# A change to a kernel

A Trainium2 kernel in raw Bass. Each change is traced through the code before it is run; then its result is given, and at the end why.

## The inputs

The reference program's inputs, by name, type and shape:

~~~text
L0_attn_inputs: float32 [4, 1024, 128]
L0_attn_nu_log: float32 [128]
L0_attn_theta_log: float32 [128]
L0_attn_B_re: float32 [128, 128]
L0_attn_B_im: float32 [128, 128]
L0_attn_C_re: float32 [128, 128]
L0_attn_C_im: float32 [128, 128]
L0_attn_D: float32 [128]
L0_attn_gamma_log: float32 [128]
L0_ffn_router_w: float32 [8, 128]
L0_ffn_router_b: float32 [8]
L0_ffn_w1: float32 [8, 1024, 128]
L0_ffn_b1: float32 [8, 1024]
L0_ffn_w2: float32 [8, 128, 512]
L0_ffn_b2: float32 [8, 128]
~~~

## The kernel

This version passes the check below. Parts that the changes do not touch are left out, as marked.

~~~python
from contextlib import ExitStack
import concourse.bass as bass
from concourse import mybir
FP32 = mybir.dt.float32
FP16 = mybir.dt.float16
I32 = mybir.dt.int32
ACT = mybir.ActivationFunctionType
ALU = mybir.AluOpType
AX = mybir.AxisListType.X
P = 128
BATCH, SEQ = 4, 1024
TOK = BATCH * SEQ
GT = SEQ // P
NE, HID, TOPK = 8, 512, 2
HB = HID // P
SLOT = 256
NTILE = TOPK * TOK // SLOT + NE - 1
REG = TOK + SLOT
ROWW = P + 2
WS = 16.0
OUTSIDE = 1 << 20
BIG = 3.0e38
TWO_PI = 6.283185307179586
PI = 3.14159274
LOG2_E, LN2_HIGH, LN2_LOW = 1.4426950408889634, 0.693359375, -2.12194440e-4
TWO_PI_PARTS = (6.28125, 0.0019350051879882812, 3.0199159819e-7)
EPS = 1e-5
BUFS = 2
STEP = 4
PEEL = 6
H0, H1 = 1, 1 + (NTILE - PEEL) // STEP
REST = PEEL + (H1 - H0) * STEP
HALF = SEQ // 2
def macaron_block(nc, x, nu_log, theta_log, b_re, b_im, c_re_t, c_im_t, d_vec, gamma_log,
                  router_t, router_b, w1_t, b1_t, w2_t, b2, out):
    ctx = ExitStack()
    with ctx:
        def sb(name, shape, dt=FP32):
            return ctx.enter_context(nc.sbuf_tensor(name, shape, dt))
        def sem(name):
            return ctx.enter_context(nc.semaphore(name))
        rows_dram = [nc.dram_tensor(f"rows{f}", [NE * REG + SLOT, ROWW], FP32, kind="Internal").ap() for f in range(2)]
        y_dram = [nc.dram_tensor(f"y{f}", [TOPK * TOK, P], FP32, kind="Internal").ap() for f in range(2)]
        xres = sb("xres", [P, BATCH, GT, P])
        yin = sb("yin", [P, 2, TOPK, GT, P])
# ... lines 46 to 53 left out
        ident = sb("ident", [P, P])
        ident16 = sb("ident16", [P, P], FP16)
        before = sb("before", [P, P], FP16)
        ones16 = sb("ones16", [P, P], FP16)
        w1h = sb("w1h", [P, NE * 2 * HID], FP16)
        w1l = sb("w1l", [P, NE * 2 * HID], FP16)
        w2h = sb("w2h", [P, NE * HB * P], FP16)
        w2l = sb("w2l", [P, NE * HB * P], FP16)
        wst = sb("wst", [P, 2, 2 * HID + HB * P])
        b1g = sb("b1g", [P, NE, 2 * HB])
        bias = sb("bias", [P, BUFS, 2 * HB])
        b2b = sb("b2b", [P, NE * P])
        rwt = sb("rwt", [P, NE])
        rbb = sb("rbb", [P, NE])
        eps_c = sb("eps_c", [P, 1])
# ... lines 69 to 85 left out
        slotf = sb("slotf", [P, GT, NE])
# ... lines 87 to 91 left out
        upto = sb("upto", [P, NE])
# ... lines 93 to 97 left out
        tex_i = sb("tex_i", [P, 2, NTILE], I32)
        pad_i = sb("pad_i", [P, 2, NE], I32)
        padrow = sb("padrow", [P, 2, ROWW])
        xt = sb("xt", [P, STEP, 2, ROWW])
        meta = sb("meta", [P, STEP, 2, 2])
        dest = sb("dest", [P, STEP, 2], I32)
        weight = sb("weight", [P, STEP, 2])
        xt_t = sb("xt_t", [P, BUFS, 2, SLOT], FP16)
        gate = sb("gate", [P, HB, SLOT])
        act = sb("act", [P, HB, SLOT])
        ysum = sb("ysum", [P, STEP, 2, P])
        yout = sb("yout", [P, STEP, 2, P])
        bst = sb("bst", [P, 2, P])
        bt = sb("bt", [P, 2, P])
# ... lines 112 to 120 left out
        ex_i = sb("ex_i", [P, 2, 4], I32)
        ctab = sb("ctab", [P, SEQ])
        stab = sb("stab", [P, SEQ])
        ge_hi, ge_lo = [b[:, :, :].rearrange("p j s -> p (j s)")[:, 0:NTILE * NE].rearrange("p (t e) -> p t e", e=NE)
                        for b in (gate, act)]
        rot = [half[:, 2 * i:2 * i + 2, :].rearrange("p j s -> p (j s)") for half in (gate, act) for i in range(2)]
        yre, yim = wst[:, 0, 0:SEQ], wst[:, 1, 0:SEQ]
        prod = sb("prod", [P, 4, SEQ])
        acth, actl = [prod[:, i, :].bitcast(FP16).rearrange("p (b j s) -> p b j s", b=BUFS, j=HB) for i in range(2)]
        bank = [ctx.enter_context(nc.psum_tensor(f"bank{i}", [P, 512], FP32)) for i in range(8)]
        up_ps, y_ps, t_ps = bank[0:4], bank[4:6], bank[6:8]
# ... lines 132 to 136 left out
        s_small = sem("s_small")
        s_w = [sem(f"s_w{i}") for i in range(2)]
        s_pool = sem("s_pool")
        s_const = sem("s_const")
        s_wh = sem("s_wh")
        s_wl = sem("s_wl")
        s_b1u = sem("s_b1u")
# ... lines 144 to 149 left out
        s_hi = sem("s_hi")
        s_low = sem("s_low")
        s_ypair = sem("s_ypair")
        s_row = sem("s_row")
        s_logit = sem("s_logit")
        s_lg = sem("s_lg")
        s_dif = sem("s_dif")
# ... lines 157 to 160 left out
        s_sent = sem("s_sent")
# ... lines 162 to 165 left out
        s_xt = [sem(f"s_xt{i}") for i in range(STEP)]
        s_t = sem("s_t")
        s_xtt = sem("s_xtt")
        s_meta = sem("s_meta")
        s_dest = sem("s_dest")
        s_bias = sem("s_bias")
        s_up = [sem(f"s_up{j}") for j in range(HB)]
        s_gate = [sem(f"s_gate{j}") for j in range(HB)]
        s_act = [sem(f"s_act{j}") for j in range(HB)]
        s_acth = [sem(f"s_acth{i}") for i in range(2)]
        s_actl = [sem(f"s_actl{i}") for i in range(2)]
        s_down = sem("s_down")
        s_ysum = sem("s_ysum")
        s_yout = sem("s_yout")
        s_ygo = sem("s_ygo")
        s_ysent = [sem(f"s_ysent{i}") for i in range(STEP)]
        s_yin = [sem(f"s_yin{i}") for i in range(2)]
        s_x1 = sem("s_x1")
        s_bsc = sem("s_bsc")
# ... lines 185 to 197 left out
        def xnt_of(n):
            kind, f, g = order[n]
            return g % 2 if kind == "lru" else 2
        def sent_before(f, tile):
            count = lambda n: (n - tile % STEP + STEP - 1) // STEP
            return f * count(NTILE) + count(tile)
        def wait(eng, semaphore, value):
            if not (isinstance(value, int) and value <= 0):
                eng.wait_ge(semaphore, value)
        def expert_tiles(eng, f, tile):
            def peeled(t):
                tile(t, t, lambda u: f * NTILE + t + u, lambda u, each: each * sent_before(f, t + u))
            for t in range(PEEL):
                peeled(t)
            with eng.Fori(H0, H1) as h:
                made = {}
                def value(step, const):
                    if (step, const) not in made:
                        made[step, const] = eng.snap(h * step + const)
                    return made[step, const]
                for t in range(PEEL, PEEL + STEP):
                    tile(t, value(STEP, t - STEP), lambda u: value(STEP, f * NTILE + t + u - STEP),
                         lambda u, each: value(each, each * (sent_before(f, t + u) - 1)))
            for t in range(REST, NTILE):
                peeled(t)
        block = ctx.enter_context(nc.Block())
        @block.sync
        def _(sp):
            small = [(rwt[:, :], router_t), (rbb[:, :], router_b.partition_broadcast(P)),
                     (b1g[:, :, :], b1_t), (b2b[:, :], b2.partition_broadcast(P)),
                     (bst[:, 0, :], b_re), (bst[:, 1, :], b_im), (ct_re[:, :], c_re_t), (ct_im[:, :], c_im_t),
                     (vec[:, 0:1], nu_log), (vec[:, 1:2], theta_log), (vec[:, 3:4], d_vec), (vec[:, 2:3], gamma_log)]
            for g in range(BATCH):
                for c in range(2):
                    ts = slice(c * GT // 2, (c + 1) * GT // 2)
                    sp.dma_start(xres[:, g, ts, :], x[g].rearrange("(t p) d -> p t d", p=P)[:, ts, :])\
                        .then_inc(s_xin[g], 16)
                if g == 0:
                    for dst, src in small:
                        sp.dma_start(dst, src).then_inc(s_small, 16)
            for e in range(NE):
                if e >= 2:
                    sp.wait_ge(s_wl, 2 * (e - 1))
                sp.dma_start(wst[:, e % 2, 0:2 * HID], w1_t[:, e, :]).then_inc(s_w[e % 2], 16)
                sp.dma_start(wst[:, e % 2, 2 * HID:], w2_t[:, e, :]).then_inc(s_w[e % 2], 16)
            for f in range(2):
                sp.wait_ge(s_tab, f + 1)
                sp.wait_ge(s_sent, 16 * TOPK * BATCH * GT * (f + 1))
                for e in range(NE):
                    row0 = sp.value_load(pad_i[0:1, f, e:e + 1], min_val=0, max_val=NE * REG - SLOT)
                    sp.dma_start(rows_dram[f][bass.ds(row0, SLOT), :].rearrange("(p r) w -> p r w", r=2),
                                 padrow[:, :, :]).then_inc(s_pad, 16)
                sp.dma_start(rows_dram[f][NE * REG:NE * REG + SLOT, :].rearrange("(p r) w -> p r w", r=2),
                             padrow[:, :, :]).then_inc(s_pad, 16)
                sp.wait_ge(s_pad, 16 * (NE + 1) * (f + 1))
                def load(t, s, n, dma):
                    row0 = sp.value_load(toff_i[0:1, f, bass.ds(s, 1)], min_val=0, max_val=NE * REG)
                    wait(sp, s_t, n(1 - STEP))
                    wait(sp, s_meta, n(1 - STEP))
                    sp.dma_start(xt[:, t % STEP, :, :],
                                 rows_dram[f][bass.ds(row0, SLOT), :].rearrange("(p r) w -> p r w", r=2))\
                        .then_inc(s_xt[t % STEP], 16)
                expert_tiles(sp, f, load)
                for t in range(NTILE - STEP, NTILE):
                    sp.wait_ge(s_ysent[t % STEP], 32 * (sent_before(f, t) + 1))
                for g in range(BATCH):
                    n = f * BATCH + g
                    if n >= 2:
                        sp.wait_ge(s_x1, n - 1)
                    for k in range(TOPK):
                        sp.dma_start(yin[:, n % 2, k, :, :],
                                     y_dram[f].rearrange("(k b t p) d -> k b p t d", k=TOPK, b=BATCH, p=P)[k, g])\
                            .then_inc(s_yin[n % 2], 16)
            for g in range(BATCH):
                sp.wait_ge(s_x1, BATCH + g + 1)
                sp.dma_start(out[g].rearrange("(t p) d -> p t d", p=P), xres[:, g, :, :]).then_inc(s_out, 16)
            sp.wait_ge(s_out, 16 * BATCH)
        @block.gpsimd
        def _(pool):
            pool.memset(ident[:, :], 0.0).then_inc(s_pool, 1)
            pool.memset(before[:, :], 1.0).then_inc(s_pool, 1)
            pool.iota(rev_i[:, 0:NE], pattern=[[-1, NE]], base=NE, channel_multiplier=0).then_inc(s_pool, 1)
            pool.iota(rev_i[:, NE:2 * NE], pattern=[[REG, NE]], base=0, channel_multiplier=0).then_inc(s_pool, 1)
            pool.iota(rev_i[:, 2 * NE:], pattern=[[1, NTILE]], base=0, channel_multiplier=0).then_inc(s_pool, 1)
            pool.iota(dest_i[:, :, :, :], pattern=[[TOK, TOPK], [SEQ, BATCH], [P, GT]], base=0,
                      channel_multiplier=1).then_inc(s_pool, 1)
            pool.wait_ge(s_pool, 2)
            pool.affine_select(out=ident[:, :], in_=ident[:, :], compare_op=ALU.not_equal, fill=1.0, base=0,
                               pattern=[[-1, P]], channel_multiplier=1).then_inc(s_pool, 1)
            pool.affine_select(out=before[:, :], in_=before[:, :], compare_op=ALU.is_gt, fill=0.0, base=0,
                               pattern=[[1, P]], channel_multiplier=-1).then_inc(s_pool, 1)
            pool.memset(ones16[:, :], 1.0).then_inc(s_pool, 1)
            def send_rows(f, g):
                pool.wait_ge(s_slot, f * BATCH + g + 1)
                for k in range(TOPK):
                    for t in range(GT):
                        pool.indirect_dma_start(
                            out=rows_dram[f], out_offset=bass.IndirectOffsetOnAxis(ap=slot_i[:, k, f, g, t:t + 1], axis=0),
                            in_=rows[:, k, g, t, :], in_offset=None).then_inc(s_sent, 16)
            last_row = pool.to_reg(TOPK * TOK - 1)
            def send_y(f, t, n):
                pool.wait_ge(s_yout, n(1))
                pool.sem_inc(s_ygo, 1)
                for r in range(2):
                    pool.indirect_dma_start(
                        out=y_dram[f],
                        out_offset=bass.IndirectOffsetOnAxis(ap=dest[:, t % STEP, r:r + 1], axis=0),
                        in_=yout[:, t % STEP, r, :], in_offset=None, bounds_check=last_row,
                        oob_is_err=False).then_inc(s_ysent[t % STEP], 16)
            def pair_outputs(f, g):
                n = f * BATCH + g
                pool.wait_ge(s_yin[n % 2], 16 * TOPK * (n // 2 + 1))
                pool.tensor_tensor(yin[:, n % 2, 0, :, :], yin[:, n % 2, 0, :, :], yin[:, n % 2, 1, :, :],
                                   ALU.add).then_inc(s_ypair, 1)
            for f in range(2):
                for g in range(BATCH):
                    send_rows(f, g)
                expert_tiles(pool, f, lambda t, s, n, dma: send_y(f, t, n))
                for g in range(BATCH):
                    pair_outputs(f, g)
        @block.scalar
        def _(act_e):
            def normalise(n):
                kind, f, g = order[n]
                act_e.wait_ge(s_var, n + 1)
                nc.scalar.activation(std[:, n % 2, :], mv[:, n % 2, :, 1], ACT.Sqrt,
                                     bias=eps_c[:, 0:1]).then_inc(s_std, 1)
# ... lines 325 to 349 left out
            def exp_dif(f, g):
                q = f * BATCH + g
                act_e.wait_ge(s_dif, q + 1)
                nc.scalar.activation(edif[:, q % 2, :], dif[:, q % 2, :], ACT.Exp).then_inc(s_edif, 1)
# ... lines 354 to 361 left out
            for g in range(BATCH):
# ... lines 363 to 367 left out
                for e in (2 * g, 2 * g + 1):
                    weight_high(e)
            act_e.wait_ge(s_btr, 1)
            nc.scalar.copy(bt[:, :, :], t_ps[0][:, 0:2 * P].rearrange("p (a d) -> p a d", a=2)).then_inc(s_bt, 1)
            def gates(t, j, n):
                act_e.wait_ge(s_up[j], n(1))
                nc.scalar.activation(gate[:, j, :], up_ps[j][:, 0:SLOT], ACT.Silu, scale=1.0 / WS,
                                     bias=bias[:, t % BUFS, j:j + 1]).then_inc(s_gate[j], 1)
            def act_high(t, half, n):
                act_e.wait_ge(s_act[2 * half + 1], n(1))
                if half == 0:
                    wait(act_e, s_down, n(1 - BUFS))
                nc.scalar.copy(acth[:, t % BUFS, 2 * half:2 * half + 2, :],
                               act[:, 2 * half:2 * half + 2, :]).then_inc(s_acth[half], 1)
            def weighted(t, ready, sent):
                act_e.wait_ge(s_ysum, ready)
                wait(act_e, s_ysent[t % STEP], sent)
                for r in range(2):
                    ins = nc.scalar.mul(yout[:, t % STEP, r, :], ysum[:, t % STEP, r, :],
                                        weight[:, t % STEP, r:r + 1])
                ins.then_inc(s_yout, 1)
            def tile(t, s, n, dma):
                act_e.wait_ge(s_bias, n(1))
                gates(t, 0, n)
                if t >= 2:
                    weighted(t - 2, n(-1), dma(-2, 32))
                gates(t, 1, n)
                gates(t, 2, n)
                act_high(t, 0, n)
                gates(t, 3, n)
                act_high(t, 1, n)
            for f in range(2):
                if f > 0:
                    for n in (number["lru", 0, 0], number["lru", 0, 1]):
                        normalise(n)
                        transposed(n)
                    for g in range(BATCH):
# ... lines 405 to 413 left out
                        exp_dif(1, g)
                act_e.wait_ge(s_tab, f + 1)
                expert_tiles(act_e, f, tile)
                for t in (NTILE - 2, NTILE - 1):
                    weighted(t, f * NTILE + t + 1, 32 * sent_before(f, t))
        @block.vector
        def _(dve):
            count = [0]
            def link(ins):
                count[0] += 1
                ins.then_inc(s_chain, 1)
                dve.wait_ge(s_chain, count[0])
            V = nc.vector
            def over_e(a):
                return a.unsqueeze(2).to_broadcast([P, GT, NE])
            def over_t(a):
                return a.unsqueeze(1).to_broadcast([P, GT, NE])
# ... lines 431 to 443 left out
            def statistics(n):
                kind, f, g = order[n]
                for t in range(GT):
                    ins = V.bn_stats(bn[:, t, :], xres[:, g, t, :])
                link(ins)
                if n >= 2:
                    dve.wait_ge(s_xn, n - 1)
                for t in range(GT):
                    ins = V.bn_aggr(mv[:, n % 2, t, :], bn[:, t, :])
                ins.then_inc(s_var, 1)
                dve.wait_ge(s_std, n + 1)
                link(V.reciprocal(rstd[:, n % 2, :], std[:, n % 2, :]))
                V.scalar_tensor_tensor(shift[:, n % 2, :], mv[:, n % 2, :, 0], -1.0, rstd[:, n % 2, :],
                                       ALU.mult, ALU.mult).then_inc(s_rstd, 1)
# ... lines 458 to 485 left out
            def weights_and_slots(f, g):
                q = f * BATCH + g
                dve.wait_ge(s_edif, q + 1)
                link(V.tensor_scalar(den[:, :], edif[:, q % 2, :], 1.0, 2.0 * WS * WS, ALU.add, ALU.mult))
                link(V.reciprocal(wk[:, 0, :], den[:, :]))
                link(V.tensor_tensor(wk[:, 1, :], wk[:, 0, :], edif[:, q % 2, :], ALU.mult))
                for k in range(TOPK):
                    link(V.tensor_copy(rows[:, k, g, :, P + 1:P + 2], wk[:, k, :].unsqueeze(2)))
                dve.wait_ge(s_rank, q + 1)
                link(V.tensor_tensor(slotf[:, :, :], rank_ps[:, 0:GT * NE].rearrange("p (t e) -> p t e", e=NE),
                                     over_t(rev_f[:, NE:2 * NE]), ALU.add))
                for k, o in enumerate((oh1, oh2)):
                    link(V.tensor_tensor(tmp8[:, :, :], slotf[:, :, :], o[:, :, :], ALU.mult))
                    link(V.tensor_reduce(slot1[:, :], tmp8[:, :, :], AX, ALU.add))
                    ins = V.tensor_copy(slot_i[:, k, f, g, :], slot1[:, :])
                    if k == 0:
                        link(ins)
                ins.then_inc(s_slot, 1)
            def tile_table(f):
                dve.wait_ge(s_cnt, f + 1)
                link(V.tensor_copy(cnt[:, :], rank_ps[:, 128:128 + NE]))
                link(V.tensor_scalar(cnt_i[:, :], cnt[:, :], float(SLOT - 1), None, ALU.add))
                link(V.tensor_scalar(cnt_i[:, :], cnt_i[:, :], SLOT.bit_length() - 1, None, ALU.logical_shift_right))
                link(V.tensor_copy(ntile[:, :], cnt_i[:, :]))
                link(V.tensor_tensor_scan(upto[:, :], ones8[:, :], ntile[:, :], 0.0, ALU.mult, ALU.add))
                link(V.tensor_tensor(pad_i[:, f, :], cnt[:, :], rev_f[:, NE:2 * NE], ALU.add))
                tiles = rev_f[:, 2 * NE:]
                def grid(a):
                    return a.unsqueeze(1).to_broadcast([P, NTILE, NE])
                link(V.tensor_tensor(ge_hi[:, :, :], tiles.unsqueeze(2).to_broadcast([P, NTILE, NE]),
                                     grid(upto[:, :]), ALU.is_ge))
                link(V.tensor_reduce(tex[:, :], ge_hi[:, :, :], AX, ALU.add))
                link(V.tensor_tensor(ntile[:, :], upto[:, :], ntile[:, :], ALU.subtract))
                link(V.tensor_tensor(ge_lo[:, :, :], tiles.unsqueeze(2).to_broadcast([P, NTILE, NE]),
                                     grid(ntile[:, :]), ALU.is_ge))
                link(V.tensor_tensor(ge_lo[:, :, :], ge_lo[:, :, :], ge_hi[:, :, :], ALU.subtract))
                link(V.scalar_tensor_tensor(base8[:, :], ntile[:, :], -float(SLOT), rev_f[:, NE:2 * NE],
                                            ALU.mult, ALU.add))
                link(V.tensor_tensor(ge_lo[:, :, :], ge_lo[:, :, :], grid(base8[:, :]), ALU.mult))
                link(V.tensor_reduce(toff[:, :], ge_lo[:, :, :], AX, ALU.add))
                link(V.scalar_tensor_tensor(toff[:, :], tiles, float(SLOT), toff[:, :], ALU.mult, ALU.add))
                link(V.tensor_scalar(slotf[:, 0, :], upto[:, :], 0.0, None, ALU.add))
                unused = ge_hi[:, :, NE - 1]
                link(V.scalar_tensor_tensor(ge_lo[:, :, 0], tiles, -float(SLOT), unused, ALU.mult, ALU.mult))
                link(V.scalar_tensor_tensor(ge_lo[:, :, 0], unused, float(NE * REG), ge_lo[:, :, 0],
                                            ALU.mult, ALU.add))
                link(V.tensor_tensor(toff_i[:, f, :], toff[:, :], ge_lo[:, :, 0], ALU.add))
                V.tensor_scalar(tex_i[:, f, :], tex[:, :], float(NE - 1), None, ALU.min).then_inc(s_tab, 1)
                dve.wait_ge(s_tab, f + 1)
            def weight_low(e):
                for i, (hi, lo, a, b) in enumerate(((w1h, w1l, 0, 2 * HID), (w2h, w2l, 2 * HID, 2 * HID + HB * P))):
                    w = b - a
                    dve.wait_ge(s_wh, 2 * e + i + 1)
                    V.scalar_tensor_tensor(lo[:, e * w:(e + 1) * w], wst[:, e % 2, a:b], WS, hi[:, e * w:(e + 1) * w],
                                           ALU.mult, ALU.subtract).then_inc(s_wl, 1)
# ... lines 541 to 560 left out
            def lru_constants():
                exponential(lam[:, 0:3], vec[:, 0:3], 3)
                link(V.tensor_scalar(lam[:, 0:1], lam[:, 0:1], -1.0, None, ALU.mult))
                exponential(lam[:, 3:4], lam[:, 0:1], 1)
                for i in range(2):
                    ins = V.tensor_scalar(bst[:, i, :], bst[:, i, :], lam[:, 2:3], None, ALU.mult)
                ins.then_inc(s_bsc, 1)
                V.tensor_scalar(diag_d[:, :], ident[:, :], vec[:, 3:4], None, ALU.mult)
                V.tensor_scalar(nct_re[:, :], ct_re[:, :], -1.0, None, ALU.mult)
                V.tensor_scalar(nct_im[:, :], ct_im[:, :], -1.0, None, ALU.mult)
                link(V.tensor_scalar(lam_i[:, 0:1], lam[:, 1:2], 1.0 / TWO_PI, None, ALU.mult))
                link(V.tensor_copy(lam[:, 7:8], lam_i[:, 0:1]))
                for part in TWO_PI_PARTS:
                    link(V.scalar_tensor_tensor(lam[:, 1:2], lam[:, 7:8], -part, lam[:, 1:2], ALU.mult, ALU.add))
                link(V.tensor_scalar(lam[:, 4:5], lam[:, 1:2], 0.5, None, ALU.mult))
                link(V.tensor_tensor(lam[:, 5:6], lam[:, 4:5], lam[:, 4:5], ALU.mult))
                sine, cosine, factorial = [], [], 1.0
                for i in range(1, 18):
                    sign = -1.0 if (i // 2) % 2 else 1.0
                    factorial *= i
                    (sine if i % 2 else cosine).insert(0, sign / factorial)
                horner(lam[:, 6:7], lam[:, 5:6], sine)
                horner(lam[:, 8:9], lam[:, 5:6], cosine + [1.0])
                link(V.tensor_tensor(lam[:, 6:7], lam[:, 6:7], lam[:, 4:5], ALU.mult))
                link(V.tensor_tensor(lam[:, 9:10], lam[:, 6:7], lam[:, 6:7], ALU.mult))
                link(V.tensor_scalar(lam[:, 9:10], lam[:, 9:10], -2.0, 1.0, ALU.mult, ALU.add))
                link(V.scalar_tensor_tensor(lam[:, 10:11], lam[:, 6:7], 2.0, lam[:, 8:9], ALU.mult, ALU.mult))
                def unit_modulus():
                    link(V.tensor_tensor(lam[:, 11:12], lam[:, 9:10], lam[:, 9:10], ALU.mult))
                    link(V.scalar_tensor_tensor(lam[:, 12:13], lam[:, 10:11], lam[:, 10:11], lam[:, 11:12],
                                                ALU.mult, ALU.add))
                    link(V.tensor_scalar(lam[:, 12:13], lam[:, 12:13], -0.5, 1.5, ALU.mult, ALU.add))
                    link(V.tensor_scalar(lam[:, 9:11], lam[:, 9:11], lam[:, 12:13], None, ALU.mult))
                unit_modulus()
                V.memset(ctab[:, 0:1], 1.0)
                link(V.memset(stab[:, 0:1], 0.0))
                n = 1
                while n < SEQ:
                    V.tensor_scalar(prod[:, 0, 0:n], stab[:, 0:n], lam[:, 10:11], None, ALU.mult)
                    link(V.tensor_scalar(prod[:, 1, 0:n], ctab[:, 0:n], lam[:, 10:11], None, ALU.mult))
                    V.scalar_tensor_tensor(ctab[:, n:2 * n], ctab[:, 0:n], lam[:, 9:10], prod[:, 0, 0:n],
                                           ALU.mult, ALU.subtract)
                    link(V.scalar_tensor_tensor(stab[:, n:2 * n], stab[:, 0:n], lam[:, 9:10], prod[:, 1, 0:n],
                                                ALU.mult, ALU.add))
                    n *= 2
                    if n < SEQ:
                        link(V.tensor_tensor(lam[:, 13:14], lam[:, 10:11], lam[:, 10:11], ALU.mult))
                        link(V.tensor_tensor(lam[:, 14:15], lam[:, 9:10], lam[:, 10:11], ALU.mult))
                        link(V.scalar_tensor_tensor(lam[:, 9:10], lam[:, 9:10], lam[:, 9:10], lam[:, 13:14],
                                                    ALU.mult, ALU.subtract))
                        link(V.tensor_scalar(lam[:, 10:11], lam[:, 14:15], 2.0, None, ALU.mult))
                        unit_modulus()
            def add_outputs(f, g):
                n = f * BATCH + g
                dve.wait_ge(s_ypair, n + 1)
                V.tensor_tensor(xres[:, g, :, :], xres[:, g, :, :], yin[:, n % 2, 0, :, :], ALU.add).then_inc(s_x1, 1)
                dve.wait_ge(s_x1, n + 1)
# ... lines 618 to 647 left out
            def first_statistics(g):
                dve.wait_ge(s_xin[g], 32)
                statistics(g)
            first_statistics(0)
            dve.wait_ge(s_small, 16 * 12)
            for g in range(BATCH):
                if g + 1 < BATCH:
                    first_statistics(g + 1)
                row_parts(0, g)
# ... lines 657 to 660 left out
                if g > 0:
                    weight_low(2 * g - 1)
            tile_table(0)
            V.tensor_scalar(b1g[:, :, HB:2 * HB], b1g[:, :, HB:2 * HB], WS, None, ALU.mult)
            link(V.tensor_scalar(b2b[:, :], b2b[:, :], WS * WS, None, ALU.mult))
            for e in (NE - 2, NE - 1):
                weight_low(e)
            lru_constants()
            def expert_of(f, s):
                return dve.value_load(tex_i[0:1, f, bass.ds(s, 1)], min_val=0, max_val=NE - 1)
            def take_tile(f, t, s, n):
                dve.wait_ge(s_t, n(1))
                V.tensor_copy(xt_t[:, t % BUFS, :, :].rearrange("p a s -> p (a s)"),
                              t16[t % BUFS][:, 0:2 * SLOT]).then_inc(s_xtt, 1)
                wait(dve, s_dest, n(1 - STEP))
                V.tensor_copy(meta[:, t % STEP, :, :], xt[:, t % STEP, :, P:]).then_inc(s_meta, 1)
                wait(dve, s_act[HB - 1], n(1 - BUFS))
                V.tensor_copy(bias[:, t % BUFS, :].unsqueeze(1),
                              b1g[:, bass.ds(expert_of(f, s), 1), :]).then_inc(s_bias, 1)
            def activate(t, j, n):
                wait(dve, s_actl[j // 2], n(0))
                dve.wait_ge(s_gate[j], n(1))
                V.scalar_tensor_tensor(act[:, j, :], up_ps[j][:, SLOT:], bias[:, t % BUFS, HB + j:HB + j + 1],
                                       gate[:, j, :], ALU.add, ALU.mult).then_inc(s_act[j], 1)
            def act_low(t, half, n):
                dve.wait_ge(s_acth[half], n(1))
                h2 = slice(2 * half, 2 * half + 2)
                V.tensor_tensor(actl[:, t % BUFS, h2, :], act[:, h2, :], acth[:, t % BUFS, h2, :],
                                ALU.subtract).then_inc(s_actl[half], 1)
            def out_bias(f, t, s, n, sent):
                e_reg = expert_of(f, s)
                dve.wait_ge(s_meta, n(1))
                wait(dve, s_ysent[t % STEP], sent)
                V.tensor_copy(dest[:, t % STEP, :], meta[:, t % STEP, :, 0])
                V.tensor_copy(weight[:, t % STEP, :], meta[:, t % STEP, :, 1]).then_inc(s_dest, 1)
                dve.wait_ge(s_down, n(1))
                V.tensor_tensor(ysum[:, t % STEP, :, :], y_ps[t % BUFS][:, 0:2 * P].rearrange("p (r d) -> p r d", r=2),
                                b2b[:, bass.ds(e_reg * P, P)].unsqueeze(1).to_broadcast([P, 2, P]),
                                ALU.add).then_inc(s_ysum, 1)
            def tile(f, t, s, n, dma):
                if t < NTILE - 1:
                    take_tile(f, t + 1, s + 1, lambda u: n(u + 1))
                if t >= 2:
                    out_bias(f, t - 2, s - 2, lambda u: n(u - 2), dma(-2, 32))
                dve.wait_ge(s_bias, n(1))
                for j in range(3):
                    activate(t, j, n)
                act_low(t, 0, n)
                activate(t, 3, n)
                act_low(t, 1, n)
            for f in range(2):
                if f > 0:
                    for g in range(2):
# ... lines 714 to 727 left out
                            statistics(number["lru", 0, 3])
                        weights_and_slots(1, g)
                    tile_table(1)
                take_tile(f, 0, 0, lambda u: f * NTILE + u)
                expert_tiles(dve, f, lambda t, s, n, dma: tile(f, t, s, n, dma))
                for t in (NTILE - 2, NTILE - 1):
                    out_bias(f, t, t, lambda u: f * NTILE + t + u, 32 * sent_before(f, t))
            for g in range(BATCH):
                add_outputs(1, g)
        @block.tensor
        def _(pe):
            T = nc.tensor
            def transpose_rows(n):
                pe.wait_ge(s_xn, n + 1)
                for c in range(2):
                    if n >= 1:
# ... lines 744 to 756 left out
            def rank(f, g):
                q = f * BATCH + g
                pe.wait_ge(s_oh, q + 1)
                if q >= 1:
                    pe.wait_ge(s_slot, q)
                ranks = rank_ps[:, 0:GT * NE].rearrange("p (t e) -> p t e", e=NE)
                T.matmul(ranks, before[:, :], oh[:, q % 2, :, :], start=True, stop=False)
                for t in range(GT - 1):
                    m = GT - 1 - t
                    T.matmul(ranks[:, t + 1:, :], ones16[:, :],
                             oh[:, q % 2, t, :].unsqueeze(1).to_broadcast([P, m, NE]), start=False, stop=False)
                T.matmul(ranks, ones16[:, :], seen[:, f, g, :].unsqueeze(1).to_broadcast([P, GT, NE]),
                         start=False, stop=True).then_inc(s_rank, 1)
                if g == BATCH - 1:
                    pe.wait_ge(s_lg, q + 1)
                    pe.wait_ge(s_slot, q + 1)
                    T.matmul(rank_ps[:, 128:128 + NE], ones16[:, :], seen[:, f, BATCH, :],
                             start=True, stop=True).then_inc(s_cnt, 1)
# ... lines 775 to 808 left out
            def transpose_tile(t, n, landed):
                pe.wait_ge(s_xt[t % STEP], landed)
                wait(pe, s_xtt, n(1 - BUFS))
                for a in range(2):
                    for r in range(2):
                        ins = T.transpose(t16[t % BUFS][:, (2 * a + r) * P:(2 * a + r + 1) * P],
                                          xt16[:, t % STEP, r, a * P:(a + 1) * P], ident16[:, :])
                ins.then_inc(s_t, 1)
            def expert_of(f, s):
                return pe.value_load(tex_i[0:1, f, bass.ds(s, 1)], min_val=0, max_val=NE - 1)
            def up(e_reg, t, n):
                for j in range(HB):
                    for half in range(2):
                        at = pe.snap(e_reg * (2 * HID) + (half * HID + j * P))
                        if j == 0 and half == 0:
                            pe.wait_ge(s_xtt, n(1))
                        if half == 0:
                            wait(pe, s_act[j], n(0))
                        o = up_ps[j][:, half * SLOT:(half + 1) * SLOT]
                        T.matmul(o, w1h[:, bass.ds(at, P)], xt_t[:, t % BUFS, 0, :], start=True, stop=False)
                        T.matmul(o, w1h[:, bass.ds(at, P)], xt_t[:, t % BUFS, 1, :], start=False, stop=False)
                        ins = T.matmul(o, w1l[:, bass.ds(at, P)], xt_t[:, t % BUFS, 0, :], start=False, stop=True)
                    ins.then_inc(s_up[j], 1)
            def down(e_reg, t, n):
                at = [pe.snap(e_reg * (HB * P) + c * P) for c in range(HB)]
                pe.wait_ge(s_actl[1], n(1))
                wait(pe, s_ysum, n(1 - BUFS))
                for r in range(2):
                    o = y_ps[t % BUFS][:, r * P:(r + 1) * P]
                    rs = slice(r * P, (r + 1) * P)
                    for c in range(HB):
                        T.matmul(o, acth[:, t % BUFS, c, rs], w2h[:, bass.ds(at[c], P)], start=(c == 0), stop=False)
                        T.matmul(o, acth[:, t % BUFS, c, rs], w2l[:, bass.ds(at[c], P)], start=False, stop=False)
                        ins = T.matmul(o, actl[:, t % BUFS, c, rs], w2h[:, bass.ds(at[c], P)], start=False,
                                       stop=(c == HB - 1))
                ins.then_inc(s_down, 1)
            def tile(f, t, s, n, dma, kept):
                if t < NTILE - 1:
                    transpose_tile(t + 1, lambda u: n(u + 1), dma(1, 16) + 16 if isinstance(s, int) else dma(1 + STEP, 16))
                e_reg = expert_of(f, s)
                up(e_reg, t, n)
                if t >= 1:
                    before = kept["expert"] if t - 1 in kept else expert_of(f, s - 1)
                    down(before, t - 1, lambda u: n(u - 1))
                kept.clear()
                kept[t] = True
                kept["expert"] = e_reg
            for f in range(2):
# ... lines 857 to 875 left out
                    rank(1, BATCH - 1)
                else:
                    pe.wait_ge(s_wl, 2 * NE)
                    pe.wait_ge(s_bt, 1)
                pe.wait_ge(s_tab, f + 1)
                transpose_tile(0, lambda u: b + u, 16 * (sent_before(f, 0) + 1))
                kept = {}
                def run(t, s, n, dma):
                    if t in (PEEL, REST):
                        kept.clear()
                    tile(f, t, s, n, dma, kept)
# ... lines 887 to 904 left out
def kernel(**inputs):
# ... lines 906 to 911 left out
    for name, a in _laid_out(inputs):
        a = np.ascontiguousarray(a)
        arrays[f"in_{name}"] = a
        args.append(nc.dram_tensor(f"in_{name}", a.shape, mb.dt.from_np(a.dtype), kind="ExternalInput").ap())
    args.append(nc.dram_tensor("out_0", (BATCH, SEQ, P), mb.dt.float32, kind="ExternalOutput").ap())
# ... lines 917 to 920 left out
~~~

## The check

Each version is built for the chip and then run in the instruction-level simulator with its race detector on. The run must end, and the outputs must be finite and agree with the reference within bounds. A version can fail by a data race, a semaphore race, a deadlock, NaN or inf, wrong values, a read of memory that it has not written, or a refusal by the build. The simulator fills memory that was never written with NaN and refuses most reads of bytes that still belong to an earlier tile.

## Change 1, to the kernel above

~~~diff
--- before.py
+++ after.py
@@ -61,8 +61,8 @@
         w2l = sb("w2l", [P, NE * HB * P], FP16)
         wst = sb("wst", [P, 2, 2 * HID + HB * P])
         b1g = sb("b1g", [P, NE, 2 * HB])
-        bias = sb("bias", [P, BUFS, 2 * HB])
-        b2b = sb("b2b", [P, NE * P])
+        bias = sb("bias", [P, STEP, 2 * HB])
+        b2p = sb("b2p", [2, NE * P], FP16)
         rwt = sb("rwt", [P, NE])
         rbb = sb("rbb", [P, NE])
         eps_c = sb("eps_c", [P, 1])
@@ -99,13 +99,11 @@
         pad_i = sb("pad_i", [P, 2, NE], I32)
         padrow = sb("padrow", [P, 2, ROWW])
         xt = sb("xt", [P, STEP, 2, ROWW])
-        meta = sb("meta", [P, STEP, 2, 2])
         dest = sb("dest", [P, STEP, 2], I32)
         weight = sb("weight", [P, STEP, 2])
         xt_t = sb("xt_t", [P, BUFS, 2, SLOT], FP16)
         gate = sb("gate", [P, HB, SLOT])
         act = sb("act", [P, HB, SLOT])
-        ysum = sb("ysum", [P, STEP, 2, P])
         yout = sb("yout", [P, STEP, 2, P])
         bst = sb("bst", [P, 2, P])
         bt = sb("bt", [P, 2, P])
@@ -121,6 +119,8 @@
         ex_i = sb("ex_i", [P, 2, 4], I32)
         ctab = sb("ctab", [P, SEQ])
         stab = sb("stab", [P, SEQ])
+        b2b = yin[0:2, 0, :, :, :].rearrange("p k t d -> p k (t d)")
+        b2h = yin[0:2, 1, :, :, :].rearrange("p k t d -> p k (t d)").bitcast(FP16)
         ge_hi, ge_lo = [b[:, :, :].rearrange("p j s -> p (j s)")[:, 0:NTILE * NE].rearrange("p (t e) -> p t e", e=NE)
                         for b in (gate, act)]
         rot = [half[:, 2 * i:2 * i + 2, :].rearrange("p j s -> p (j s)") for half in (gate, act) for i in range(2)]
@@ -137,6 +137,7 @@
         s_small = sem("s_small")
         s_w = [sem(f"s_w{i}") for i in range(2)]
         s_pool = sem("s_pool")
+        s_b2 = sem("s_b2")
         s_const = sem("s_const")
         s_wh = sem("s_wh")
         s_wl = sem("s_wl")
@@ -150,7 +151,6 @@
         s_hi = sem("s_hi")
         s_low = sem("s_low")
         s_ypair = sem("s_ypair")
-        s_row = sem("s_row")
         s_logit = sem("s_logit")
         s_lg = sem("s_lg")
         s_dif = sem("s_dif")
@@ -166,18 +166,17 @@
         s_xt = [sem(f"s_xt{i}") for i in range(STEP)]
         s_t = sem("s_t")
         s_xtt = sem("s_xtt")
-        s_meta = sem("s_meta")
         s_dest = sem("s_dest")
-        s_bias = sem("s_bias")
+        s_bias = [sem(f"s_bias{i}") for i in range(STEP)]
         s_up = [sem(f"s_up{j}") for j in range(HB)]
         s_gate = [sem(f"s_gate{j}") for j in range(HB)]
         s_act = [sem(f"s_act{j}") for j in range(HB)]
         s_acth = [sem(f"s_acth{i}") for i in range(2)]
         s_actl = [sem(f"s_actl{i}") for i in range(2)]
         s_down = sem("s_down")
-        s_ysum = sem("s_ysum")
         s_yout = sem("s_yout")
         s_ygo = sem("s_ygo")
+        s_xgo = sem("s_xgo")
         s_ysent = [sem(f"s_ysent{i}") for i in range(STEP)]
         s_yin = [sem(f"s_yin{i}") for i in range(2)]
         s_x1 = sem("s_x1")
@@ -224,7 +223,7 @@
         @block.sync
         def _(sp):
             small = [(rwt[:, :], router_t), (rbb[:, :], router_b.partition_broadcast(P)),
-                     (b1g[:, :, :], b1_t), (b2b[:, :], b2.partition_broadcast(P)),
+                     (b1g[:, :, :], b1_t), (b2b[:, 0, :], b2.partition_broadcast(2)),
                      (bst[:, 0, :], b_re), (bst[:, 1, :], b_im), (ct_re[:, :], c_re_t), (ct_im[:, :], c_im_t),
                      (vec[:, 0:1], nu_log), (vec[:, 1:2], theta_log), (vec[:, 3:4], d_vec), (vec[:, 2:3], gamma_log)]
             for g in range(BATCH):
@@ -242,21 +241,26 @@
                 sp.dma_start(wst[:, e % 2, 2 * HID:], w2_t[:, e, :]).then_inc(s_w[e % 2], 16)
             for f in range(2):
                 sp.wait_ge(s_tab, f + 1)
-                sp.wait_ge(s_sent, 16 * TOPK * BATCH * GT * (f + 1))
                 for e in range(NE):
                     row0 = sp.value_load(pad_i[0:1, f, e:e + 1], min_val=0, max_val=NE * REG - SLOT)
                     sp.dma_start(rows_dram[f][bass.ds(row0, SLOT), :].rearrange("(p r) w -> p r w", r=2),
                                  padrow[:, :, :]).then_inc(s_pad, 16)
                 sp.dma_start(rows_dram[f][NE * REG:NE * REG + SLOT, :].rearrange("(p r) w -> p r w", r=2),
                              padrow[:, :, :]).then_inc(s_pad, 16)
+                sp.wait_ge(s_sent, 16 * TOPK * BATCH * GT * (f + 1))
                 sp.wait_ge(s_pad, 16 * (NE + 1) * (f + 1))
                 def load(t, s, n, dma):
                     row0 = sp.value_load(toff_i[0:1, f, bass.ds(s, 1)], min_val=0, max_val=NE * REG)
                     wait(sp, s_t, n(1 - STEP))
-                    wait(sp, s_meta, n(1 - STEP))
+                    wait(sp, s_dest, n(1 - STEP))
                     sp.dma_start(xt[:, t % STEP, :, :],
                                  rows_dram[f][bass.ds(row0, SLOT), :].rearrange("(p r) w -> p r w", r=2))\
                         .then_inc(s_xt[t % STEP], 16)
+                    expert = sp.value_load(tex_i[0:1, f, bass.ds(s, 1)], min_val=0, max_val=NE - 1)
+                    wait(sp, s_act[HB - 1], n(1 - STEP))
+                    sp.dma_start(bias[:, t % STEP, :].unsqueeze(1), b1g[:, bass.ds(expert, 1), :])\
+                        .then_inc(s_bias[t % STEP], 16)
+                sp.wait_ge(s_b1u, 1)
                 expert_tiles(sp, f, load)
                 for t in range(NTILE - STEP, NTILE):
                     sp.wait_ge(s_ysent[t % STEP], 32 * (sent_before(f, t) + 1))
@@ -287,6 +291,18 @@
             pool.affine_select(out=before[:, :], in_=before[:, :], compare_op=ALU.is_gt, fill=0.0, base=0,
                                pattern=[[1, P]], channel_multiplier=-1).then_inc(s_pool, 1)
             pool.memset(ones16[:, :], 1.0).then_inc(s_pool, 1)
+            pool.wait_ge(s_pool, 9)
+            pool.wait_ge(s_small, 16 * 12)
+            pool.tensor_scalar(b2b[:, 1, :], b2b[:, 0, :], WS * WS, None, ALU.mult).then_inc(s_b2, 1)
+            pool.wait_ge(s_b2, 1)
+            pool.tensor_copy(b2h[:, 0, 0:NE * P], b2b[:, 1, :]).then_inc(s_b2, 1)
+            pool.wait_ge(s_b2, 2)
+            pool.tensor_tensor(b2b[:, 0, :], b2b[:, 1, :], b2h[:, 0, 0:NE * P], ALU.subtract).then_inc(s_b2, 1)
+            pool.wait_ge(s_b2, 3)
+            pool.tensor_scalar(b2h[:, 1, 0:NE * P], b2b[:, 0, :], ident[0:2, 1:2], None, ALU.mult).then_inc(s_b2, 1)
+            pool.tensor_scalar(b2p[:, :], b2h[:, 0, 0:NE * P], ident[0:2, 0:1], None, ALU.mult).then_inc(s_b2, 1)
+            pool.wait_ge(s_b2, 5)
+            pool.tensor_tensor(b2p[:, :], b2p[:, :], b2h[:, 1, 0:NE * P], ALU.add).then_inc(s_b2, 1)
             def send_rows(f, g):
                 pool.wait_ge(s_slot, f * BATCH + g + 1)
                 for k in range(TOPK):
@@ -295,6 +311,12 @@
                             out=rows_dram[f], out_offset=bass.IndirectOffsetOnAxis(ap=slot_i[:, k, f, g, t:t + 1], axis=0),
                             in_=rows[:, k, g, t, :], in_offset=None).then_inc(s_sent, 16)
             last_row = pool.to_reg(TOPK * TOK - 1)
+            def take_meta(t, n, dma):
+                pool.wait_ge(s_xt[t % STEP], dma(STEP, 16))
+                wait(pool, s_ysent[t % STEP], dma(0, 32))
+                pool.sem_inc(s_xgo, 1)
+                pool.tensor_copy(dest[:, t % STEP, :], xt[:, t % STEP, :, P])
+                pool.tensor_copy(weight[:, t % STEP, :], xt[:, t % STEP, :, P + 1]).then_inc(s_dest, 1)
             def send_y(f, t, n):
                 pool.wait_ge(s_yout, n(1))
                 pool.sem_inc(s_ygo, 1)
@@ -312,7 +334,13 @@
             for f in range(2):
                 for g in range(BATCH):
                     send_rows(f, g)
-                expert_tiles(pool, f, lambda t, s, n, dma: send_y(f, t, n))
+                for t in range(2):
+                    take_meta(t, lambda u: f * NTILE + t + u, lambda u, each: each * sent_before(f, t + u))
+                def tile(t, s, n, dma):
+                    if t + 2 < NTILE:
+                        take_meta(t + 2, lambda u: n(u + 2), lambda u, each: dma(u + 2, each))
+                    send_y(f, t, n)
+                expert_tiles(pool, f, tile)
                 for g in range(BATCH):
                     pair_outputs(f, g)
         @block.scalar
@@ -372,30 +400,31 @@
             def gates(t, j, n):
                 act_e.wait_ge(s_up[j], n(1))
                 nc.scalar.activation(gate[:, j, :], up_ps[j][:, 0:SLOT], ACT.Silu, scale=1.0 / WS,
-                                     bias=bias[:, t % BUFS, j:j + 1]).then_inc(s_gate[j], 1)
+                                     bias=bias[:, t % STEP, j:j + 1]).then_inc(s_gate[j], 1)
             def act_high(t, half, n):
                 act_e.wait_ge(s_act[2 * half + 1], n(1))
                 if half == 0:
                     wait(act_e, s_down, n(1 - BUFS))
                 nc.scalar.copy(acth[:, t % BUFS, 2 * half:2 * half + 2, :],
                                act[:, 2 * half:2 * half + 2, :]).then_inc(s_acth[half], 1)
-            def weighted(t, ready, sent):
-                act_e.wait_ge(s_ysum, ready)
-                wait(act_e, s_ysent[t % STEP], sent)
+            def weighted(t, n, dma):
+                act_e.wait_ge(s_dest, n(1))
+                wait(act_e, s_ysent[t % STEP], dma(0, 32))
+                act_e.wait_ge(s_down, n(1))
                 for r in range(2):
-                    ins = nc.scalar.mul(yout[:, t % STEP, r, :], ysum[:, t % STEP, r, :],
+                    ins = nc.scalar.mul(yout[:, t % STEP, r, :], y_ps[t % BUFS][:, r * P:(r + 1) * P],
                                         weight[:, t % STEP, r:r + 1])
                 ins.then_inc(s_yout, 1)
             def tile(t, s, n, dma):
-                act_e.wait_ge(s_bias, n(1))
+                act_e.wait_ge(s_bias[t % STEP], dma(STEP, 16))
                 gates(t, 0, n)
-                if t >= 2:
-                    weighted(t - 2, n(-1), dma(-2, 32))
                 gates(t, 1, n)
                 gates(t, 2, n)
                 act_high(t, 0, n)
                 gates(t, 3, n)
                 act_high(t, 1, n)
+                if t >= 1:
+                    weighted(t - 1, lambda u: n(u - 1), lambda u, each: dma(u - 1, each))
             for f in range(2):
                 if f > 0:
                     for n in (number["lru", 0, 0], number["lru", 0, 1]):
@@ -414,8 +443,8 @@
                         exp_dif(1, g)
                 act_e.wait_ge(s_tab, f + 1)
                 expert_tiles(act_e, f, tile)
-                for t in (NTILE - 2, NTILE - 1):
-                    weighted(t, f * NTILE + t + 1, 32 * sent_before(f, t))
+                t = NTILE - 1
+                weighted(t, lambda u: f * NTILE + t + u, lambda u, each: each * sent_before(f, t + u))
         @block.vector
         def _(dve):
             count = [0]
@@ -524,7 +553,6 @@
                 link(V.tensor_tensor(ge_lo[:, :, :], ge_lo[:, :, :], grid(base8[:, :]), ALU.mult))
                 link(V.tensor_reduce(toff[:, :], ge_lo[:, :, :], AX, ALU.add))
                 link(V.scalar_tensor_tensor(toff[:, :], tiles, float(SLOT), toff[:, :], ALU.mult, ALU.add))
-                link(V.tensor_scalar(slotf[:, 0, :], upto[:, :], 0.0, None, ALU.add))
                 unused = ge_hi[:, :, NE - 1]
                 link(V.scalar_tensor_tensor(ge_lo[:, :, 0], tiles, -float(SLOT), unused, ALU.mult, ALU.mult))
                 link(V.scalar_tensor_tensor(ge_lo[:, :, 0], unused, float(NE * REG), ge_lo[:, :, 0],
@@ -650,6 +678,7 @@
                 statistics(g)
             first_statistics(0)
             dve.wait_ge(s_small, 16 * 12)
+            V.tensor_scalar(b1g[:, :, HB:2 * HB], b1g[:, :, HB:2 * HB], WS, None, ALU.mult).then_inc(s_b1u, 1)
             for g in range(BATCH):
                 if g + 1 < BATCH:
                     first_statistics(g + 1)
@@ -661,52 +690,30 @@
                 if g > 0:
                     weight_low(2 * g - 1)
             tile_table(0)
-            V.tensor_scalar(b1g[:, :, HB:2 * HB], b1g[:, :, HB:2 * HB], WS, None, ALU.mult)
-            link(V.tensor_scalar(b2b[:, :], b2b[:, :], WS * WS, None, ALU.mult))
             for e in (NE - 2, NE - 1):
                 weight_low(e)
             lru_constants()
-            def expert_of(f, s):
-                return dve.value_load(tex_i[0:1, f, bass.ds(s, 1)], min_val=0, max_val=NE - 1)
-            def take_tile(f, t, s, n):
+            def take_tile(t, n):
                 dve.wait_ge(s_t, n(1))
                 V.tensor_copy(xt_t[:, t % BUFS, :, :].rearrange("p a s -> p (a s)"),
                               t16[t % BUFS][:, 0:2 * SLOT]).then_inc(s_xtt, 1)
-                wait(dve, s_dest, n(1 - STEP))
-                V.tensor_copy(meta[:, t % STEP, :, :], xt[:, t % STEP, :, P:]).then_inc(s_meta, 1)
-                wait(dve, s_act[HB - 1], n(1 - BUFS))
-                V.tensor_copy(bias[:, t % BUFS, :].unsqueeze(1),
-                              b1g[:, bass.ds(expert_of(f, s), 1), :]).then_inc(s_bias, 1)
             def activate(t, j, n):
                 wait(dve, s_actl[j // 2], n(0))
                 dve.wait_ge(s_gate[j], n(1))
-                V.scalar_tensor_tensor(act[:, j, :], up_ps[j][:, SLOT:], bias[:, t % BUFS, HB + j:HB + j + 1],
+                V.scalar_tensor_tensor(act[:, j, :], up_ps[j][:, SLOT:], bias[:, t % STEP, HB + j:HB + j + 1],
                                        gate[:, j, :], ALU.add, ALU.mult).then_inc(s_act[j], 1)
             def act_low(t, half, n):
                 dve.wait_ge(s_acth[half], n(1))
                 h2 = slice(2 * half, 2 * half + 2)
                 V.tensor_tensor(actl[:, t % BUFS, h2, :], act[:, h2, :], acth[:, t % BUFS, h2, :],
                                 ALU.subtract).then_inc(s_actl[half], 1)
-            def out_bias(f, t, s, n, sent):
-                e_reg = expert_of(f, s)
-                dve.wait_ge(s_meta, n(1))
-                wait(dve, s_ysent[t % STEP], sent)
-                V.tensor_copy(dest[:, t % STEP, :], meta[:, t % STEP, :, 0])
-                V.tensor_copy(weight[:, t % STEP, :], meta[:, t % STEP, :, 1]).then_inc(s_dest, 1)
-                dve.wait_ge(s_down, n(1))
-                V.tensor_tensor(ysum[:, t % STEP, :, :], y_ps[t % BUFS][:, 0:2 * P].rearrange("p (r d) -> p r d", r=2),
-                                b2b[:, bass.ds(e_reg * P, P)].unsqueeze(1).to_broadcast([P, 2, P]),
-                                ALU.add).then_inc(s_ysum, 1)
-            def tile(f, t, s, n, dma):
-                if t < NTILE - 1:
-                    take_tile(f, t + 1, s + 1, lambda u: n(u + 1))
-                if t >= 2:
-                    out_bias(f, t - 2, s - 2, lambda u: n(u - 2), dma(-2, 32))
-                dve.wait_ge(s_bias, n(1))
+            def tile(t, s, n, dma):
                 for j in range(3):
                     activate(t, j, n)
                 act_low(t, 0, n)
                 activate(t, 3, n)
+                if t < NTILE - 1:
+                    take_tile(t + 1, lambda u: n(u + 1))
                 act_low(t, 1, n)
             for f in range(2):
                 if f > 0:
@@ -728,10 +735,8 @@
                             statistics(number["lru", 0, 3])
                         weights_and_slots(1, g)
                     tile_table(1)
-                take_tile(f, 0, 0, lambda u: f * NTILE + u)
-                expert_tiles(dve, f, lambda t, s, n, dma: tile(f, t, s, n, dma))
-                for t in (NTILE - 2, NTILE - 1):
-                    out_bias(f, t, t, lambda u: f * NTILE + t + u, 32 * sent_before(f, t))
+                take_tile(0, lambda u: f * NTILE + u)
+                expert_tiles(dve, f, tile)
             for g in range(BATCH):
                 add_outputs(1, g)
         @block.tensor
@@ -831,25 +836,27 @@
                     ins.then_inc(s_up[j], 1)
             def down(e_reg, t, n):
                 at = [pe.snap(e_reg * (HB * P) + c * P) for c in range(HB)]
+                bias_at = pe.snap(e_reg * P)
+                wait(pe, s_yout, n(1 - BUFS))
                 pe.wait_ge(s_actl[1], n(1))
-                wait(pe, s_ysum, n(1 - BUFS))
                 for r in range(2):
                     o = y_ps[t % BUFS][:, r * P:(r + 1) * P]
                     rs = slice(r * P, (r + 1) * P)
+                    T.matmul(o, ones16[0:2, :], b2p[:, bass.ds(bias_at, P)], start=True, stop=False)
                     for c in range(HB):
-                        T.matmul(o, acth[:, t % BUFS, c, rs], w2h[:, bass.ds(at[c], P)], start=(c == 0), stop=False)
+                        T.matmul(o, acth[:, t % BUFS, c, rs], w2h[:, bass.ds(at[c], P)], start=False, stop=False)
                         T.matmul(o, acth[:, t % BUFS, c, rs], w2l[:, bass.ds(at[c], P)], start=False, stop=False)
                         ins = T.matmul(o, actl[:, t % BUFS, c, rs], w2h[:, bass.ds(at[c], P)], start=False,
                                        stop=(c == HB - 1))
                 ins.then_inc(s_down, 1)
             def tile(f, t, s, n, dma, kept):
                 if t < NTILE - 1:
-                    transpose_tile(t + 1, lambda u: n(u + 1), dma(1, 16) + 16 if isinstance(s, int) else dma(1 + STEP, 16))
+                    transpose_tile(t + 1, lambda u: n(u + 1), dma(1 + STEP, 16))
                 e_reg = expert_of(f, s)
                 up(e_reg, t, n)
                 if t >= 1:
-                    before = kept["expert"] if t - 1 in kept else expert_of(f, s - 1)
-                    down(before, t - 1, lambda u: n(u - 1))
+                    last = kept["expert"] if t - 1 in kept else expert_of(f, s - 1)
+                    down(last, t - 1, lambda u: n(u - 1))
                 kept.clear()
                 kept[t] = True
                 kept["expert"] = e_reg
@@ -876,6 +883,7 @@
                     rank(1, BATCH - 1)
                 else:
                     pe.wait_ge(s_wl, 2 * NE)
+                    pe.wait_ge(s_b2, 6)
                     pe.wait_ge(s_bt, 1)
                 pe.wait_ge(s_tab, f + 1)
                 transpose_tile(0, lambda u: b + u, 16 * (sent_before(f, 0) + 1))
~~~

### Trace

**Step 1. Hunks in order.**
- `bias` grows to STEP slots. `b2b` [P, 1024] goes, `b2p` [2, 1024] FP16 arrives.
- `meta` and `ysum` go. `b2b` and `b2h` become views of `yin` partitions 0:2.
- Semaphores: `s_b2`, `s_xgo` and four `s_bias` arrive; `s_row`, `s_meta`, `s_ysum` go.
- SP: `b2` is broadcast to 2 partitions; the pad DMAs precede the `s_sent` wait; `load` waits on `s_dest` instead of `s_meta` and also fetches `bias`; `s_b1u` is awaited.
- Pool: builds `b2p`; `take_meta` fills `dest` and `weight`, two tiles ahead of `send_y`.
- ACT: `weighted` reads `y_ps` for tile t-1.
- DVE: the dead `slotf` copy goes; the `b1g` scaling moves early; `out_bias` goes; `take_tile` moves late.
- PE: `down` starts with a K=2 bias matmul and waits on `s_yout`; `landed` is rewritten; `before` becomes `last`; `s_b2` is awaited.

**Step 2. The bias rows.** `yin[0:2, 0]` is [2, 2, 1024] FP32, so each `b2b` row holds NE*P = 1024 values. `b2h` has 2048 FP16 per row and uses 1024. `s_pool` gets 2 memsets, 4 iotas, 2 selects and 1 memset, which is 9, matching `pool.wait_ge(s_pool, 9)`. `small` has 12 entries, matching 16 * 12. `ident[0:2, 1:2]` is (0, 1), so `b2h[:, 1]` is (0, low). `ident[0:2, 0:1]` is (1, 0), so `b2p` becomes (high, 0). The final add gives (high, low), and `ones16[0:2, :]` sums the two rows. There are six `s_b2` increments, and PE waits for 6. All operands are in SBUF, which GpSimd may use. The values agree with the old WS*WS bias.

**Step 3. Do pads race with scattered rows?** Expert e's rows take `e*REG` to `e*REG+cnt-1`, and its pad starts at `e*REG+cnt` for 256 rows. REG = 4096 + 256 keeps that inside the region. The bytes are disjoint, and both waits still precede the first `load`.

**Step 4. The bias DMA.** The slot t%4 is rewritten after `wait(sp, s_act[HB - 1], n(1 - STEP))`, so tile t-4's gates and activations are over. ACT waits for `dma(STEP, 16)`: for tile 0 that is 16*sent_before(0,4) = 16, and for tile 4 it is 32. DVE reads `bias` after `s_gate[j]`, which follows that wait. `b1g` is final by `sp.wait_ge(s_b1u, 1)`.

**Step 5. ACT, PE and the y banks.** In PE tile t, `down(t-1)` waits for `s_yout` of tile t-3, the last user of that y bank. ACT reads tile t-1 after `s_down`, by which time the matmuls are complete. At t=1, `weighted(0)` asks `s_dest >= 1` and `s_down >= 1`. PE's tile 1 runs `down(0)` after `up(1)`, which needs `s_xtt >= 2`, given by DVE in tile 0. No cycle there. One `start=True` for each r clears the bank's bits, yet the r=0 group is already finished, so its data remains.

**Step 6. The late `take_tile`.** Tile t+1's transposes precede `up(t)` on PE and wait for `s_xtt` of tile t-1 only. Thus DVE's wait for `s_t` inside tile t can be met. The Trainium skill states that matmuls complete in program order, so `s_t` of t+1 also covers `up(t-1)`'s reads of `xt_t`. The new `landed` equals the old one: for t=0, 16*sent_before(0,5) = 16.

**Step 7. Loop limits.** NTILE = 2*4096/256 + 7 = 39, tiles 0 to 38. PEEL = 6 and H1 = 1 + 33//4 = 9, so h runs 1 to 8, and REST = 6 + 8*4 = 38. Inside the loop the Python `t` is 6, 7, 8, 9, while the real tile is t - 4 + 4h. At h=8 the real tiles are 34, 35, 36, 37. Tile 38 is peeled.

**Step 8. Does Pool's two-tile lookahead stay inside 39 tiles?** The guard is `if t + 2 < NTILE:`. It tests the Python `t`, at most 9 in the loop, so it is always true there. First trips: tile 0 takes meta 2, and tile 5 takes meta 7. Middle trip: h=1, t=6 takes meta 8, waiting for `s_xt[0]` at 16*h + 16*(sent_before(0,12)-1) = 16 + 32 = 48, which is loads 0, 4 and 8. That is right. Last trip: at h=8, t=8 is real tile 36 and takes meta 38. Then t=9 is real tile 37 and takes meta 39, a tile that does not exist.

**Step 9. What that wait needs.** For t=9, `dma(STEP + 2, 16)` uses sent_before(0,15): residue 3, (15-3+3)//4 = 3. The value is 16*h + 16*2, so at h=8 it is 160. In f=0, `s_xt[3]` is raised by tiles 3, 7, ..., 35, which is (39-3+3)//4 = 9 loads, or 144. The tenth increment on that semaphore is the load of tile 3 in f=1.

**Step 10. Could SP reach f=1's load first?** After `expert_tiles`, SP runs `sp.wait_ge(s_ysent[t % STEP], 32 * (sent_before(f, t) + 1))` for tiles 35 to 38. Tile 37 has residue 1: sent_before = (37-1+3)//4 = 9, so it asks 320. Pool sends tile 37's outputs in `send_y`, called after `take_meta` in the same body. Pool stands at `s_xt[3] >= 160`, so `s_ysent[1]` stays at 288. SP waits for Pool and Pool waits for SP. Every schedule reaches this.

**Step 11. Are the other engines' lookaheads affected?** PE and DVE look one tile ahead: real tile 37 takes 38, which exists, and peeled tile 38 is excluded by `t < NTILE - 1`. ACT looks backward only. The fault belongs to Pool's distance of two against a single peeled tail tile.

**Step 12. Remaining places.** `dest` and `weight` are rewritten after `s_ysent` of the slot's previous tile, and DMA reads of them are complete at that full count. After f=0, DVE no longer waits for the last `s_down`, while `prod` shares bytes with `acth`. The first DVE lines of f=1 are left out, so that remains open, and it lies behind the stall. Hidden uses of `s_row` cannot be seen. SBUF use drops, since `b2b`, `meta` and `ysum` leave.

**Step 13. Weighing.** The build operands look legal, and no race shows before the end of the first expert pass. The certain fault is Pool's wait for 160 on `s_xt[3]`, where only 144 can arrive before Pool itself moves. The forecast is a deadlock at real tile 37 of f=0.

Verdict before the run: it deadlocks (chance of passing: 3 in 100).

### Result

The version deadlocked.

~~~text
DeadlockException: Deadlock detected!
simulate(): machine quiescent with 15 timeline(s) still parked — deadlock:
  Core 0: PL waits for SP, SP waits for PL.
  The program has branches, so an instruction said to be still to come may never run.
  Core 0: PL is stuck at I-1507 (EventSemaphore, just before kernel.py:318): s_xt3 (Sem137) is 144 and must be >= 160. SP I-852 (DMACopy, kernel.py:256) would add 16, but come
~~~

## Trying a fix

Steps 8 to 10 found it. Pool's kernel.py:318 is the `s_xt` wait in `take_meta`; 144 and 160 are step 9's numbers for `s_xt3`. The cut message also names SP's `load`. Two tail tiles are needed; `PEEL = 5` supplies them and keeps the lookahead.

~~~diff
--- before.py
+++ after.py
@@ -28,5 +28,5 @@
 BUFS = 2
 STEP = 4
-PEEL = 6
+PEEL = 5
 H0, H1 = 1, 1 + (NTILE - PEEL) // STEP
 REST = PEEL + (H1 - H0) * STEP
~~~

H1 stays 9 and REST becomes 37, so the loop ends at tile 36, which takes meta 38; tiles 37 and 38 are peeled and the guard excludes 39. Loop waits stay nonnegative, and slot residues hold since STEP is unchanged. Pool needs two more distinct loop values. Left-out lines that use PEEL, and the second pass with `prod` over `acth`, are the remaining risks; a pass is likely. Chance of passing: 82 in 100.

The patched version passed the check.

The pass confirms that two tail tiles cure the fault; it was not run on a chip. No overlap and no part of the change is given up. The quote "Pool's kernel.py:318 is the `s_xt` wait" is false: line 318 is the `dest` copy, and the wait comes before it. The `prod` risk was a guess at left-out lines.

## Why change 1 failed

The deciding rule comes from the code: a wait must be reachable by increments that do not depend on it. Before the change Pool had no lookahead, and PE and DVE looked one tile ahead, which one peeled tail tile covers. The Trainium skill's page "Debugging Trainium Hangs" lists unsatisfiable semaphore waits as a cause of hangs, so a chip would hang too (not run).

The trace in hindsight. The forecast of the deadlock was right, and steps 8 to 10 decided it.

Step 6 is false in "wait for `s_xtt` of tile t-1 only": `transpose_tile` also has `pe.wait_ge(s_xt[t % STEP], landed)`.

Step 12 is false in "DMA reads of them are complete": only `dest` is read by the DMA, while `weight` is read by `nc.scalar.mul`, covered because `send_y` follows `s_yout`.

Step 12's doubt about `prod` and `acth` rests on left-out lines. The patched version leaves them alone and passes the simulator with its race detector on, so no race was found there; a chip was not tried. Step 3 relies on unprinted one-hot code for the slot values.

To carry over. When a loop body with a lookahead is shared by peeled tiles and a runtime loop, test the guard at the last trip with the real tile number: where the guard sees only the Python index, the lookahead distance must not exceed the number of tiles peeled after the loop.
